# A change to a kernel

A Trainium2 kernel in raw Bass. Each change is traced through the code before it is run; then its result is given, and at the end why.

## The inputs

From the reference program:

~~~python
kernel_name = 'mk_recurrent_d1_jaxref_r8_0e30f8'
~~~

The reference program's inputs, by name, type and shape:

~~~text
L0_attn_x: float32 [4, 512, 256]
L0_attn_Wq: float32 [256, 128]
L0_attn_Wk: float32 [256, 128]
L0_attn_Wkg1: float32 [256, 16]
L0_attn_Wkg2: float32 [16, 128]
L0_attn_bkg2: float32 [128]
L0_attn_Wv: float32 [256, 256]
L0_attn_Wg: float32 [256, 256]
L0_attn_bg: float32 [256]
L0_attn_Wo: float32 [256, 256]
L0_attn_ln1_w: float32 [256]
L0_attn_ln2_w: float32 [256]
L0_attn_W1: float32 [256, 704]
L0_attn_W3: float32 [256, 704]
L0_attn_W2: float32 [704, 256]
L0_ffn_router_w: float32 [16, 256]
L0_ffn_expert_bias: float32 [16]
L0_ffn_gate_proj: float32 [16, 256, 224]
L0_ffn_up_proj: float32 [16, 256, 224]
L0_ffn_down_proj: float32 [16, 224, 256]
~~~

## The kernel

This version passes the check below. Parts that the changes do not touch are left out, as marked.

~~~python
from contextlib import ExitStack
import concourse.bass as bass
from concourse import mybir
F32 = mybir.dt.float32
F32R = mybir.dt.float32r
F16 = mybir.dt.float16
I32 = mybir.dt.int32
U32 = mybir.dt.uint32
ALU = mybir.AluOpType
ACT = mybir.ActivationFunctionType
AX = mybir.AxisListType
P = 128
EPS = 1e-5
RSQRT_MAGIC = 0x5F3759DF
NEG_HALF_MAGIC = RSQRT_MAGIC - 0x400000 + 0x40000000
NEWTON = 3
def sem_chain(eng, sem, base, per=0, it=0, between=None):
    count = [base]
    def step(ins):
        if ins is None:
            return count[0]
        count[0] += 1
        ins.then_inc(sem, 1)
        if between:
            between()
        eng.wait_ge(sem, it * per + count[0])
        return count[0]
    return step
def build_block(nc, x, Wq, Wk, Wkg1, Wkg2, bkg2, Wv, Wg, bg, Wo, ln1_w, ln2_w, W1, W3, W2,
                router_w, expert_bias, gate_proj, up_proj, down_proj, out):
    B, L, D = x.shape
    T = B * L
    NT = T // P
    TPB = L // P
    KC = D // P
    E, _, I = gate_proj.shape
    F = W1.shape[1]
    QK = Wq.shape[1]
    R = Wkg1.shape[1]
    H = 16
    KD = QK // H
    HD = D // H
    DH = HD // KC
    KS = float(HD) ** -0.5
    NORMALIZER = 16.0
    TOP = 4
    SLOT_TILES = -(-(T * TOP // P + E - 1) // 4) * 4
    SLOTS = SLOT_TILES * P
    USED_TILES = (T * TOP + E * (P - 1)) // P
    assert USED_TILES == SLOT_TILES - 1
    PAIR = 2
    FILL_ROWS = 2 * PAIR * P
    FILLS = SLOTS // FILL_ROWS
    assert FILLS * FILL_ROWS == SLOTS and T % P == 0
    ROW = D + 2 + E
    SCALE_C, TOKEN_C, WEIGHT_C = D, D + 1, D + 2
    HK = I // 2
    IC = 2
    assert QK == P and D == 2 * P and B * H * KD * HD == 4 * P * HD and L == 512
    QC, KCOL, ZC, VC, GC = 0, QK, 2 * QK, 3 * QK, 3 * QK + D
    WA = 3 * QK + 2 * D
    FT = [(c * P, min(P, F - c * P)) for c in range((F + P - 1) // P)]
    NF = len(FT)
    FULL = F // P * P
    REST = F - FULL
    assert 2 * REST == P
    HP = [slice(0, P)] * (NF - 1) + [slice(REST, P)]
    xr = x.rearrange("b l d -> (b l) d").rearrange("(t p) d -> p t d", p=P)
    outr = out.rearrange("b l d -> (b l) d").rearrange("(t p) d -> p t d", p=P)
    v_dram = nc.dram_tensor("v_scratch", (B, HD, H, L), F32, kind="Internal").ap()
    rows_dram = nc.dram_tensor("rows_scratch", (SLOTS, ROW), F32, kind="Internal").ap()
    y_dram = [nc.dram_tensor(f"y_scratch{i}", (T + P, D), F32, kind="Internal").ap() for i in range(2)]
    with ExitStack() as ctx:
        def sem(name):
            return ctx.enter_context(nc.semaphore(name))
        def sb(name, shape, dt, scope=ctx):
            return scope.enter_context(nc.sbuf_tensor(name, shape, dt))
# ... lines 78 to 137 left out
        def rsb(name, shape=(P, NT, E), dt=F32):
            return sb(name, list(shape), dt, rt)
# ... lines 140 to 177 left out
        UN = 16
# ... lines 179 to 181 left out
        X = sb("X", [P, UN, ROW], F32)
# ... lines 183 to 191 left out
        turn_ps = ctx.enter_context(nc.psum_tensor("turn_ps", [P, 2, 512], F32))
        mm_ps = ctx.enter_context(nc.psum_tensor("mm_ps", [P, 4, 512], F32))
        sum_ps = ctx.enter_context(nc.psum_tensor("sum_ps", [P, 2, 512], F32))
        PS = T0, T1 = [turn_ps[:, i, :] for i in range(2)]
        M = [mm_ps[:, i, :] for i in range(4)]
        O0, O1 = [sum_ps[:, i, :] for i in range(2)]
        K_BANK, A_BANK = M[3], O1
        SUM_BANKS = [T0, T1] + M + [O0, O1]
        NBANK = 3
        s = {n: sem(n) for n in """
            const_pool const_dve x_in0 x_in1 x_in2 x_in3 wqk_in wv_in wg_in wz_in ln1_in bz_in bg_in late_in stats ln_chain ln_ready
            an_ready anhi_ready anlo_ready xn_ready wk1_t wk1_copied wz_ready rw_t wprep_act wprep_dve w13_in
            wo_in w2_in zero_fill tp_ready proj_ready evac_act evac_dve z_ready zs_ready
            a_ready dve_chain pool_chain act_chain exp_ready m16_ready cum_ready route_ready own_ready own_turned ex_in
            scatter zero_slot zero_row bz_neg wv_mean wv_ready dve_max vt_ready vt_out0 vt_out1 prep_done vr_in0 vr_in1
            k_bank a_bank kv_ready st_ready qs_ready gla_used oT_evac pool_turn act_turn tpo_ready sq_ready
            head_dve on_ready tpb_ready gs_ready og_ready wo_ready xb_ready ms_ready
            row_dve row_rstd an2_ready tpn_ready an2hi_ready an2lo_ready gu_ready sg_ready hf_ready w2_ready xc_ready y_zero ew_ready ewh_ready wd_in xt_ready xh_ready xe_ready eg_ready sl_ready
# ... lines 210 to 216 left out
        def rsqrt_seed(step, r, v, magic=RSQRT_MAGIC):
            step(nc.vector.tensor_scalar(r.bitcast(I32), v.bitcast(I32), 1, None, ALU.logical_shift_right))
            nc_i = nc.vector.tensor_scalar(r.bitcast(I32), r.bitcast(I32), -1.0, float(magic), ALU.mult, ALU.add)
            return nc_i
        def rsqrt_newton_neg(step, r, neg_half_v, t):
            for n in range(NEWTON):
                step(nc.vector.tensor_tensor(t, r, r, ALU.mult))
                step(nc.vector.tensor_tensor(t, t, neg_half_v, ALU.mult))
                ins = nc.vector.scalar_tensor_tensor(out=r, in0=t, scalar=1.5, in1=r, op0=ALU.add, op1=ALU.mult)
                if n < NEWTON - 1:
                    step(ins)
            return ins
# ... lines 229 to 232 left out
        def hk_view(ap, from_hk):
            return ap.rearrange("p (h k) -> p k h", k=KD) if from_hk else ap.rearrange("p (k h) -> p k h", k=KD)
        def qk_view(ap):
            return ap.rearrange("p (w k h) -> p w k h", w=2, k=KD)
        def qk_raw(c):
            return wa_raw[:, c, QC:QC + 2 * QK].rearrange("p (w h k) -> p w k h", w=2, k=KD)
        def dh_view(c, part, col):
            return w_a[:, part, c, col:col + D].rearrange("p (d h) -> p d h", d=HD)
        def dh_raw(c, col):
            return wa_raw[:, c, col:col + D].rearrange("p (h d) -> p d h", d=HD)
        V0_OUT, V1_OUT, Z_OUT, K_OUT, LG_OUT, Q_OUT, G0_OUT, G1_OUT = range(8)
        LOW_PARTS = {V0_OUT: 2 * KC, V1_OUT: 2 * KC, Z_OUT: 3 * KC, K_OUT: 3 * KC, LG_OUT: 3 * KC + 1, Q_OUT: 4 * KC + 1,
                     G0_OUT: 5 * KC + 1, G1_OUT: 5 * KC + 1}
        OUTS = 8
        COLS = {Z_OUT: ZC, K_OUT: KCOL, V0_OUT: VC, V1_OUT: VC + P, Q_OUT: QC, G0_OUT: GC, G1_OUT: GC + P}
        ACT_NTH = {Z_OUT: 1, K_OUT: 2, Q_OUT: 3, G0_OUT: 4, G1_OUT: 5}
        DVE_NTH = {LG_OUT: 1}
        bank_of = lambda p, i: M[(p * OUTS + i) % NBANK]
        STEP_ENDS = [4, 7, 10, 13, 16, 19, 22, 24]
        def outs_at(u):
            return [(1 + m // OUTS, m % OUTS) for m in range(STEP_ENDS[u - 1] if u else 0, STEP_ENDS[u])]
        def turned_before(p, i):
            return p + 1 if i == G0_OUT and p < B - 1 else None
        def triple(pe, out_ap, pairs):
            for n, (lhsT, rhs) in enumerate(pairs):
                last = nc.tensor.matmul(out_ap, lhsT, rhs, start=(n == 0), stop=(n == len(pairs) - 1))
            return last
        U = HD // 2
        SCATTER_FROM = 5
        TOK = lambda b: bass.ds(b * L, L)
        TILES = lambda b, i=0, n=TPB: bass.ds(b * TPB + i, n)
        pair_bc = lambda ap: ap.rearrange("p (a l) -> p a l", a=1).to_broadcast((P, 2, L))
        QUARTER = P // 4
        PER = QUARTER // H
        def value_dim(u, j):
            n = 2 * u + j
            return n // DH * DH + n % 4 * PER + n % DH // 4
        def wait(eng, sem_, value):
            if not isinstance(value, int) or value > 0:
                eng.wait_ge(sem_, value)
        def turns(eng, step_fn):
            batch = lambda i: i if 0 <= i < B else None
            for it in range(1, B + 2):
                for u in range(U):
                    step_fn(batch(it), batch(it - 1), batch(it - 2), u)
        head4 = lambda ap: ap.rearrange("p (t h) -> p t h", t=TPB)
        def attention_over(eng):
            eng.wait_ge(s["xc_ready"], 2 * B + 2)
        GROUPS = SLOT_TILES // UN
        assert GROUPS * UN == SLOT_TILES
        LAST_U = UN - 2
        def expert(eng, t):
            return eng.value_load(tile_expert[0:1, bass.ds(t, 1)], min_val=0, max_val=E - 1)
        PIECES = NT // 2
        TPP = NT // PIECES
# ... lines 288 to 290 left out
        def experts_at(c, u):
            if not isinstance(c, int):
                return ()
            e = (c - B + 2) * U + u - 1
            return (E - 2, E - 1) if e == E - 2 else (e,) if e >= 0 else ()
        block = ctx.enter_context(nc.Block())
        @block.sync
        def _(sp):
            def load_x(c):
                sp.dma_start(xn[:, c * TPB:(c + 1) * TPB, :], xr[:, c * TPB:(c + 1) * TPB, :]).then_inc(xq[c], 16)
# ... lines 301 to 306 left out
            def strided(w, offset, ap):
                return bass.AP(tensor=w.tensor, offset=w.offset + offset, ap=ap)
# ... lines 309 to 327 left out
            sp.dma_start(w2[HP[-1], nfull, :], W2[nfull * P:F]).then_inc(s["w2_in"], 16)
            sp.sem_inc(vt_out[0], 16)
            sp.sem_inc(vt_out[1], 16)
            def store_values(b, c):
                sp.wait_ge(s["vt_ready"], b * 2 + (c + 1))
                sp.dma_start(v_dram[bass.ds(b, 1), c * DH:(c + 1) * DH].rearrange("b d h l -> (b d h) l"),
                             vt[:, c, :]).then_inc(vt_out[c], 16)
            def load_values(b, u):
                if u % 4 == 0:
                    sp.wait_ge(vt_out[u // 4], 16 * (b + 2))
                if b > 0 or u >= 2:
                    sp.wait_ge(s["kv_ready"], b * U + (u + 1))
                for j in range(2):
                    src = v_dram[bass.ds(b, 1), value_dim(u, j)].rearrange("b h l -> (b h) l")
                    sp.dma_start(vrep[:, u % 2, j, :], bass.AP(tensor=src.tensor, offset=src.offset,
                                                               ap=[[0, KD], [L, H], [1, L]])).then_inc(vr_in[u % 2], 16)
# ... lines 344 to 348 left out
            def fill_rows(n):
                for _, i in zip(range(n), fills):
                    sp.dma_start(rows_dram[i * FILL_ROWS:(i + 1) * FILL_ROWS].rearrange("(n p r) c -> p n (r c)", p=P, r=PAIR),
                                 zrow[:, :, :].rearrange("p (a r) c -> p a (r c)", a=1)
                                 .to_broadcast((P, FILL_ROWS // (PAIR * P), PAIR * ROW))).then_inc(s["zero_fill"], 16)
# ... lines 354 to 366 left out
            def load_gate_up(e):
                for i, w in enumerate((gate_proj, up_proj)):
                    sp.dma_start(gu_raw[:, e + 1, :, i * I:(i + 1) * I],
                                 w[e].rearrange("(c p) n -> p c n", p=P)).then_inc(raw_in[e // 2], 16)
            for e in range(E):
                load_gate_up(e)
            def load_down(e0, e1):
                sp.dma_start(wd[:, e0:e1, :, :].rearrange("p e i d -> p (e i) d"),
                             down_proj[e0:e1].rearrange("e (i p) d -> p (e i) d", p=HK)).then_inc(s["wd_in"], 16)
            def load_rows(g, u):
                sp.dma_start(X[:, u, :], rows_dram[bass.ds((g * UN + u) * P, P), :]).then_inc(x_in[u], 16)
# ... lines 378 to 390 left out
            def load_sum(i, c):
                sp.dma_start((ysum, ysum2)[i][c].rearrange("p (t d) -> p t d", t=TPP),
                             y_dram[i].rearrange("(t p) d -> p t d", p=P)[:, c * TPP:(c + 1) * TPP, :])\
                    .then_inc(x_in[PIECES * i + c], 16)
# ... lines 395 to 402 left out
                    load_sum(1, c + PIECES // 2)
            for c in range(PIECES):
                sp.wait_ge(s["out_ready"], c + 1)
                sp.dma_start(outr[:, c * TPP:(c + 1) * TPP, :], ysum[c].rearrange("p (t d) -> p t d", t=TPP))\
                    .then_inc(s["out_done"], 16)
            sp.wait_ge(s["out_done"], 16 * PIECES)
        @block.gpsimd
        def _(pool):
            step = sem_chain(pool, s["pool_chain"], 0)
            step(nc.gpsimd.memset(zrow[:, :, :], 0.0))
            nc.gpsimd.iota(zero_token.bitcast(I32), pattern=[[1, PAIR], [0, 1]], base=0,
                           channel_multiplier=PAIR).then_inc(s["zero_slot"], 1)
            step(nc.gpsimd.iota(rows[:, :, TOKEN_C:TOKEN_C + 1].bitcast(U32), pattern=[[P, NT], [0, 1]], base=0,
                                channel_multiplier=1))
            for m in (ident, ident16):
                step(nc.gpsimd.memset(m[:, :], 0.0))
                step(nc.gpsimd.affine_select(out=m[:, :], in_=m[:, :], compare_op=ALU.not_equal, fill=1.0, base=0,
                                             pattern=[[-1, P]], channel_multiplier=1))
            step(nc.gpsimd.memset(ones16[:, :], 1.0))
            step(nc.gpsimd.affine_select(out=before16[:, :], in_=ones16[:, :], compare_op=ALU.is_gt, fill=0.0, base=0,
                                         pattern=[[1, P]], channel_multiplier=-1))
            step(nc.gpsimd.iota(head_i[:, :], pattern=[[-1, H]], base=H, channel_multiplier=1))
            step(nc.gpsimd.memset(sumk[:, :], 0.0))
            step(nc.gpsimd.memset(restart[:, :, :], 1.0))
            step(nc.gpsimd.memset(restart[:, :, 0:1], 0.0))
            step(nc.gpsimd.memset(one_e[:, :], 1.0))
            step(nc.gpsimd.iota(steps128[:, :, :], pattern=[[0, E], [P, NT]], base=0, channel_multiplier=0,
                                allow_small_or_imprecise_dtypes=True))
            nc.gpsimd.iota(tile_no[:, :], pattern=[[0, 1]], base=0, channel_multiplier=1,
                           allow_small_or_imprecise_dtypes=True).then_inc(s["const_pool"], 1)
            def normed_rows(t):
                nc.gpsimd.tensor_scalar(rows[:, t, 0:D], xn[:, t, :], rsq[:, 1, t:t + 1], shift[:, 1, t:t + 1], ALU.mult,
                                        ALU.add).then_inc(s["an_ready"], 1)
            def decay_sum(p):
                pool.wait_ge(s["z_ready"], p + 1)
                nc.gpsimd.tensor_tensor(zr[:, :], zr[:, :], ze[:, :], ALU.add).then_inc(s["zs_ready"], 1)
            pool.wait_ge(s["ln_ready"], 1)
            for t in range(TPB):
                normed_rows(t)
            decay_sum(0)
            pool.wait_ge(s["ln_ready"], 2)
            for t in range(TPB, 2 * TPB):
                normed_rows(t)
            def product(a, u):
                pool.wait_ge(s["st_ready"], a * 2 * U + (2 * u + 6))
                pool.wait_ge(s["gla_used"], a * U + (u + 1))
                pool.sem_inc(s["pool_turn"], 1)
                nc.gpsimd.tensor_tensor(qs[:, u % 2, :, :], st[:, u % 2, :, :], pair_bc(q_sb[:, TOK(a)]),
                                        ALU.mult).then_inc(s["qs_ready"], 1)
            def mlp_weights(c, part):
                raw = w13_raw[:, c, :]
                if part == 0:
                    step(nc.gpsimd.tensor_scalar(raw, raw, ln2[:, c:c + 1], 1.0, ALU.mult, ALU.mult))
                if part == 1:
                    step(nc.gpsimd.tensor_scalar(w13[:, 0, c, :], raw, 1.0, 1.0, ALU.mult, ALU.mult))
                if part == 2:
                    step(nc.gpsimd.tensor_tensor(w13[:, 1, c, :], raw, w13[:, 0, c, :], ALU.subtract))
            pool.sem_inc(s["qs_ready"], 2)
            pool.wait_ge(s["evac_act"], ACT_NTH[Q_OUT])
            pool.wait_ge(s["w13_in"], 64)
            pool.wait_ge(s["late_in"], 32)
            for u in range(U):
                for p, i in outs_at(u):
                    if i == Z_OUT:
                        decay_sum(p)
                product(0, u)
                if u == 0:
                    pool.wait_ge(s["ln_ready"], 3)
                if u < 2:
                    for t in range((u + 2) * TPB, (u + 3) * TPB):
                        normed_rows(t)
                else:
                    mlp_weights((u - 2) // 3, (u - 2) % 3)
            pool.sem_inc(s["prep_done"], 1)
            scatters = iter([(t, j) for t in range(NT) for j in range(TOP)])
            def scatter(n):
                for _, (t, j) in zip(range(n), scatters):
                    nc.gpsimd.indirect_dma_start(
                        rows_dram, bass.IndirectOffsetOnAxis(ap=slot_u[:, t, j:j + 1], axis=0),
                        rows[:, t, :], None).then_inc(s["scatter"], 16)
            def step_fn(a, b, c, u):
                if a is not None:
                    if u == 0:
                        pool.wait_ge(s["evac_act"], len(ACT_NTH) * a + ACT_NTH[Q_OUT])
                    product(a, u)
                if b == 0 and u == SCATTER_FROM:
                    pool.wait_ge(s["route_ready"], 1)
                    pool.wait_ge(s["zero_fill"], 16 * FILLS)
                if b is not None and (b > 0 or u >= SCATTER_FROM):
                    scatter(2 if b == 0 else 3)
            turns(pool, step_fn)
            pool.wait_ge(s["pool_turn"], U * B)
            pool.wait_ge(s["scatter"], 16 * NT * TOP)
            pool.sem_inc(s["y_slots"], UN)
            pool.wait_ge(s["y_zero"], 16 * U)
            def add_out(g, u):
                pool.wait_ge(s["ye_ready"], g * UN + (u + 3))
                wait(pool, y_out[u % 2], g * (16 * UN // 2) + 16 * (u // 2))
                pool.sem_inc(s["y_slots"], 1)
                nc.gpsimd.indirect_dma_start(
                    y_dram[u % 2], bass.IndirectOffsetOnAxis(ap=X[:, u, TOKEN_C:TOKEN_C + 1].bitcast(U32), axis=0),
                    y[:, u, :], None, compute_op=ALU.add).then_inc(y_out[u % 2], 16)
# ... lines 505 to 512 left out
        def _(act):
# ... lines 514 to 533 left out
            def router_high():
                act.wait_ge(s["rw_t"], 1)
                nc.scalar.activation(rw[:, 0, :, :], RWp, ACT.Copy).then_inc(s["wprep_act"], 1)
            def gate_weights():
                act.wait_ge(s["wg_in"], 16)
                for c in range(KC):
                    nc.scalar.activation(dh_view(c, 0, GC), dh_raw(c, GC), ACT.Copy,
                                         scale=ln1[:, c:c + 1]).then_inc(s["wprep_act"], 1)
            def zero(rows, sem_):
                n, w = rows.shape[0] // P, rows.shape[1]
                act.dma_start(rows.rearrange("(n p) c -> p n c", p=P),
                              zrow[:, 0:1, 0:w].to_broadcast((P, n, w))).then_inc(s[sem_], 16)
            def high_rows(p):
                for c in range(KC):
                    act.wait_ge(s["tp_ready"], p * KC + (c + 1))
                    if p >= 2:
                        act.wait_ge(s["proj_ready"], (p - 1) * OUTS)
                    nc.scalar.activation(anT[:, p % 2, 0, c, :], PS[c], ACT.Copy).then_inc(s["anhi_ready"], 1)
            def decay(p):
                act.wait_ge(s["zs_ready"], p + 1)
                nc.scalar.activation(A_BANK if p == 0 else a_sb[:, TOK(p)], zr[:, :], ACT.Exp,
                                     scale=-1.0 / NORMALIZER).then_inc(s["a_bank"] if p == 0 else s["a_ready"], 1)
            def take_out(p, i):
                if i == LG_OUT:
                    decay(p)
                if i == LG_OUT:
                    return
                act.wait_ge(s["proj_ready"], p * OUTS + (i + 1))
                if i in (V0_OUT, V1_OUT):
                    c = i - V0_OUT
                    act.wait_ge(vt_out[c], 16 * (p + 1))
                    nc.scalar.activation(vt[:, c, :], bank_of(p, i), ACT.Copy).then_inc(s["vt_ready"], 1)
                if i == Z_OUT:
                    nc.scalar.activation(zr[:, :], bank_of(p, i), ACT.Relu, scale=-1.0, bias=bz_neg[:, 0:1])
                    nc.scalar.activation(ze[:, :], bank_of(p, i), ACT.Abs, bias=bz[:, 0:1]).then_inc(s["evac_act"], 1)
                    act.wait_ge(s["evac_act"], len(ACT_NTH) * p + 1)
                    nc.scalar.activation(ze[:, :], ze[:, :], ACT.Exp, scale=-1.0).then_inc(s["act_chain"], 1)
                    act.wait_ge(s["act_chain"], p + 1)
                    nc.scalar.activation(ze[:, :], ze[:, :], ACT.Ln, bias=1.0).then_inc(s["z_ready"], 1)
                if i == K_OUT and p == 0:
                    nc.scalar.activation(K_BANK, bank_of(p, i), ACT.Copy).then_inc(s["evac_act"], 1)
                    act.sem_inc(s["k_bank"], 1)
                if i == K_OUT and p > 0:
                    nc.scalar.activation(k_sb[:, TOK(p)], bank_of(p, i), ACT.Copy).then_inc(s["evac_act"], 1)
                if i == Q_OUT:
                    nc.scalar.activation(q_sb[:, TOK(p)], bank_of(p, i), ACT.Copy).then_inc(s["evac_act"], 1)
                if i in (G0_OUT, G1_OUT):
                    c = i - G0_OUT
                    nc.scalar.activation(g_sb[:, c, TOK(p)], bank_of(p, i), ACT.Identity,
                                         bias=bgT[:, c:c + 1]).then_inc(s["evac_act"], 1)
            def fill_bank(bank, src, a, ready):
                nc.scalar.activation(bank, src[:, TOK(a)], ACT.Copy).then_inc(s[ready], 1)
            def value_half(a, half):
                act.wait_ge(s["gla_used"], a * U + (2 + (8 if half else 4)))
                wait(act, s["tpo_ready"], a * 2)
                nc.scalar.activation(oT[:, half, :], O0, ACT.Copy).then_inc(s["oT_evac"], 1)
            act.sem_inc(s["oT_evac"], 2)
            high_rows(0)
            router_high()
            take_out(0, V0_OUT)
            gate_weights()
            act.wait_ge(s["bz_neg"], 1)
            act.wait_ge(s["bg_in"], 16 * KC)
            for i in range(V1_OUT, OUTS):
                take_out(0, i)
            act.wait_ge(s["zero_row"], 1)
            high_rows(1)
            for u in range(U):
                for p, i in outs_at(u):
                    if turned_before(p, i):
                        high_rows(turned_before(p, i))
                    take_out(p, i)
                for t in (2 * u, 2 * u + 1):
                    act.wait_ge(s["an_ready"], t + 1)
                    nc.scalar.activation(xn[:, t, :], xn[:, t, :], ACT.Identity, scale=rsq[:, 0, t:t + 1],
                                         bias=shift[:, 0, t:t + 1]).then_inc(s["xn_ready"], 1)
                if u == 4:
                    value_half(0, 0)
            act.wait_ge(s["evac_act"], len(ACT_NTH) * B)
            act.wait_ge(s["a_ready"], B - 1)
            def next_banks(a):
                act.wait_ge(s["kv_ready"], (a + 1) * U + 2)
                fill_bank(K_BANK, k_sb, a + 1, "k_bank")
                act.wait_ge(s["st_ready"], (a + 1) * 2 * U + 4)
                fill_bank(A_BANK, a_sb, a + 1, "a_bank")
# ... lines 619 to 623 left out
            nc.scalar.preload_act_table(ACT.Silu)
            act.sem_inc(s["xh_ready"], 2)
            def rows_high(g, u):
                act.wait_ge(s["xt_ready"], g * UN + (u + 1))
                if not (isinstance(g, int) and g == 0 and u < 2):
                    act.wait_ge(s["eg_ready"], g * UN + (u + 1))
                nc.scalar.activation(xT[:, u % 2, 0, :, :].rearrange("p c n -> p (c n)"), PS[u % 2][:, 0:KC * P],
                                     ACT.Copy).then_inc(s["xh_ready"], 1)
            def gate_silu(c, m):
                act.wait_ge(s["gu_ready"], c * 2 * NF + (2 * m + 1))
                act.wait_ge(s["hf_ready"], c * NF + (m + 1))
                nc.scalar.activation(sg[HP[m], m % 2, :], M[2 * m % NBANK][0:FT[m][1], :], ACT.Silu).then_inc(s["sg_ready"], 1)
            def step_fn(a, b, c, u):
# ... lines 637 to 641 left out
                if b is not None:
# ... lines 643 to 649 left out
                    if u == 2:
                        wait(act, s["wo_ready"], b * 2)
                        act.sem_inc(s["act_turn"], 1)
                        nc.scalar.activation(gs[:, :, :], g_sb[:, :, TOK(b)], ACT.Silu).then_inc(s["gs_ready"], 1)
                    if u == 6:
                        for t in range(TPB):
                            if t % 2 == 0:
                                act.wait_ge(s["xb_ready"], b * 2 + (t // 2 + 1))
                                act.sem_inc(s["act_turn"], 1)
                            nc.scalar.activation(on[:, t, :], xn[:, TILES(b, t, 1), :].rearrange("p a d -> p (a d)"), ACT.Square,
                                                 accum_out=grow[3][:, t:t + 1]).then_inc(s["ms_ready"], 1)
                    if u == 7:
                        act.wait_ge(s["row_rstd"], b + 1)
                        wait(act, s["tpn_ready"], b * KC)
                        act.sem_inc(s["act_turn"], 1)
                        for t in range(TPB):
                            nc.scalar.activation(an2[:, t, :], xn[:, TILES(b, t, 1), :].rearrange("p a d -> p (a d)"), ACT.Copy,
# ... lines 667 to 686 left out
            attention_over(act)
            act.sem_inc(s["he_ready"], 2)
            act.sem_inc(s["ye_ready"], 2)
            def tile_silu(g, u):
                t = g * UN
                act.wait_ge(s["eg_ready"], t + (u + 3))
                act.wait_ge(s["hm_ready"], t + (u + 1))
                nc.scalar.activation(sl[:, u % 2, :], M[u % 2][:, 0:I], ACT.Silu, scale=X[:, u, SCALE_C:SCALE_C + 1])\
                    .then_inc(s["sl_ready"], 1)
            def tile_rest(g, u):
                t = g * UN
                act.wait_ge(s["ht_ready"], t + (u + 3))
                act.wait_ge(s["dn_ready"], t + (u + 1))
                nc.scalar.activation(hT[:, u % 2, :, :], M[2 + u % 2][0:HK, 0:IC * P].rearrange("p (i n) -> p i n", i=IC),
                                     ACT.Copy).then_inc(s["he_ready"], 1)
            def tile_out(g, u):
                t = g * UN
                e = expert(act, t + u)
                act.wait_ge(s["dn_ready"], t + (u + 3))
                act.wait_ge(s["y_slots"], g * UN + (u + 3))
                act.sem_inc(s["act_turn3"], 1)
                nc.scalar.activation(y[:, u, :], sum_ps[:, u % 2, 0:D], ACT.Copy, scale=X[:, u, bass.ds(e + WEIGHT_C, 1)])\
                    .then_inc(s["ye_ready"], 1)
# ... lines 710 to 733 left out
        def _(dve):
            step = sem_chain(dve, s["dve_chain"], 0)
            mean, var = mv[:, :, 0], mv[:, :, 1]
            def statistics(c):
                dve.wait_ge(xq[c], 16)
                for t in range(c * TPB, (c + 1) * TPB):
                    nc.vector.bn_stats(bst[:, t, :], xn[:, t, :]).then_inc(s["stats"], 1)
            def scales(t0, t1, stats):
                ts = slice(t0, t1)
                dve.wait_ge(s["stats"], stats)
                for t in range(t0, t1):
                    nc.vector.bn_aggr(mv[:, t, :], bst[:, t, :]).then_inc(s["stats"], 1)
                dve.wait_ge(s["stats"], stats + (t1 - t0))
                nc.vector.tensor_scalar(nhalf[:, 0, ts], var[:, ts], -0.5, -0.5 * EPS, ALU.mult, ALU.add)\
                    .then_inc(s["ln_chain"], 1)
                step(nc.vector.tensor_scalar(nhalf[:, 1, ts], var[:, ts], -0.5 * (1.0 + EPS), -0.5 * EPS * EPS, ALU.mult, ALU.add))
                step(rsqrt_seed(step, rsq[:, :, ts], nhalf[:, :, ts], NEG_HALF_MAGIC))
                step(rsqrt_newton_neg(step, rsq[:, :, ts], nhalf[:, :, ts], rsq_t[:, :, ts]))
                step(nc.vector.scalar_tensor_tensor(
                    out=shift[:, :, ts], in0=rsq[:, :, ts], scalar=-1.0,
                    in1=mv[:, ts, 0:1].rearrange("p t a -> p a t").to_broadcast((P, 2, t1 - t0)), op0=ALU.mult, op1=ALU.mult))
                dve.sem_inc(s["ln_ready"], 1)
            def row_scales(t0, t1):
                ts = slice(t0, t1)
                step(nc.vector.tensor_tensor(ctmp[:, ts], rsq[:, 0, ts], rsq[:, 1, ts], ALU.mult))
                step(nc.vector.scalar_tensor_tensor(
                    out=rows[:, ts, SCALE_C:SCALE_C + 1].rearrange("p t a -> p (t a)"), in0=ctmp[:, ts], scalar=-2.0,
                    in1=nhalf[:, 1, ts], op0=ALU.mult, op1=ALU.mult))
            statistics(0)
            scales(0, TPB, TPB)
            dve.wait_ge(s["wk1_t"], 1)
            nc.vector.tensor_copy(wk1T[:, :, :], WK1p).then_inc(s["wk1_copied"], 1)
# ... lines 766 to 774 left out
            def qk_low(w):
                for c in range(KC):
                    dve.wait_ge(s["wprep_act"], c + 1)
                    nc.vector.scalar_tensor_tensor(out=qk_view(w_a[:, 1, c, QC:QC + 2 * QK])[:, w], in0=qk_raw(c)[:, w],
                                                   scalar=ln1[:, c:c + 1], in1=qk_view(w_a[:, 0, c, QC:QC + 2 * QK])[:, w],
                                                   op0=ALU.mult, op1=ALU.subtract).then_inc(s["wprep_dve"], 1)
            def dh_low(col, before):
                for c in range(KC):
                    dve.wait_ge(s["wprep_act"], before + c + 1)
                    nc.vector.scalar_tensor_tensor(out=dh_view(c, 1, col), in0=dh_raw(c, col), scalar=ln1[:, c:c + 1],
                                                   in1=dh_view(c, 0, col),
                                                   op0=ALU.mult, op1=ALU.subtract).then_inc(s["wprep_dve"], 1)
            def decay_low():
                dve.wait_ge(s["wprep_act"], 2 * KC)
                for c in range(KC):
                    nc.vector.scalar_tensor_tensor(out=hk_view(w_a[:, 1, c, ZC:ZC + QK], False), in0=hk_view(Zp[:, c, :], True),
                                                   scalar=ln1[:, c:c + 1], in1=hk_view(w_a[:, 0, c, ZC:ZC + QK], False),
                                                   op0=ALU.mult, op1=ALU.subtract).then_inc(s["wprep_dve"], 1)
            def router_low():
                dve.wait_ge(s["wprep_act"], 3 * KC + 1)
                nc.vector.tensor_tensor(rw[:, 1, :, :], RWp, rw[:, 0, :, :], ALU.subtract).then_inc(s["wprep_dve"], 1)
            def low_rows(p):
                for c in range(KC):
                    dve.wait_ge(s["anhi_ready"], p * KC + (c + 1))
                    nc.vector.tensor_tensor(anT[:, p % 2, 1, c, :], PS[c], anT[:, p % 2, 0, c, :],
                                            ALU.subtract).then_inc(s["anlo_ready"], 1)
            def take_out(p, i):
                if i not in DVE_NTH:
                    return
                dve.wait_ge(s["proj_ready"], p * OUTS + (i + 1))
                if i == LG_OUT:
                    ts = slice(p * TPB, (p + 1) * TPB)
                    nc.vector.tensor_tensor(lg[:, ts, :], bank_of(p, i)[:, 0:TPB * E].rearrange("p (t e) -> p t e", e=E),
                                            rows[:, ts, SCALE_C:SCALE_C + 1].to_broadcast((P, TPB, E)),
                                            ALU.mult).then_inc(s["evac_dve"], 1)
            qk_low(1)
            dh_low(VC, 2 * KC)
            low_rows(0)
            decay_low()
            router_low()
            qk_low(0)
            dve.wait_ge(s["bz_in"], 16)
            nc.vector.tensor_scalar(bz_neg[:, :], bz[:, :], -1.0, None, ALU.mult).then_inc(s["bz_neg"], 1)
            dh_low(GC, 3 * KC + 1)
            row_scales(0, TPB)
            take_out(0, LG_OUT)
            dve.wait_ge(s["const_pool"], 1)
            step(nc.vector.tensor_scalar(head_m[:, :], head_i[:, :], H - 1, None, ALU.bitwise_and))
            nc.vector.tensor_scalar(sumk[:, P - H:P], head_m[:, :], 0.0, KS, ALU.is_equal, ALU.mult).then_inc(s["const_dve"], 1)
            dve.wait_ge(s["zero_slot"], 1)
            nc.vector.tensor_scalar(zero_token.bitcast(I32), zero_token.bitcast(I32), P - 1, T, ALU.bitwise_and,
                                    ALU.bitwise_or).then_inc(s["zero_row"], 1)
            statistics(1)
            scales(TPB, 2 * TPB, 3 * TPB)
            low_rows(1)
            dve.sem_inc(s["kv_ready"], 2)
            dve.sem_inc(s["st_ready"], 4)
            def recurrence(a, u):
                r = u % 2
                dve.wait_ge(vr_in[r], a * 16 * U + 32 * (u // 2 + 1))
                dve.wait_ge(s["st_ready"], a * 2 * U + (2 * u + 2))
                if u == 0:
                    dve.wait_ge(s["k_bank"], a + 1)
                nc.vector.tensor_tensor(kv[:, r, :, :], vrep[:, r, :, :], pair_bc(K_BANK),
                                        ALU.mult).then_inc(s["kv_ready"], 1)
                yield
                dve.wait_ge(s["kv_ready"], a * U + (u + 3))
                dve.wait_ge(s["qs_ready"], a * U + (u + 1))
                if u == 0:
                    dve.wait_ge(s["a_bank"], a + 1)
                for j in range(2):
                    nc.vector.tensor_tensor_scan(st[:, r, j, :], A_BANK, kv[:, r, j, :], 0.0,
                                                 ALU.mult, ALU.add).then_inc(s["st_ready"], 1)
                    if j == 0:
                        yield
            FIRST = U
            BESIDE = 4
            for u in range(FIRST):
                for _ in recurrence(0, u):
                    pass
                if u == 0:
                    row_scales(TPB, 2 * TPB)
                    statistics(2)
                    statistics(3)
                if u == 1:
                    scales(2 * TPB, NT, 6 * TPB)
                    row_scales(2 * TPB, NT)
                for p, i in outs_at(u):
                    if turned_before(p, i):
                        low_rows(turned_before(p, i))
                    take_out(p, i)
            def recurrences_beside_routing():
                for u in range(BESIDE):
                    yield from recurrence(1, u)
                    yield
            beside = recurrences_beside_routing()
            step = sem_chain(dve, s["dve_chain"], step(None), between=lambda: next(beside, None))
            dve.wait_ge(s["proj_ready"], OUTS * B)
            dve.wait_ge(s["evac_dve"], len(DVE_NTH) * B)
            step(nc.vector.tensor_tensor(lg[:, :, :], lg[:, :, :],
                                         eb[:, :].rearrange("p (a e) -> p a e", a=1).to_broadcast((P, NT, E)), ALU.add))
            for t in range(NT):
                nc.vector.max(m8[:, t, :], lg[:, t, :]).then_inc(s["dve_max"], 1)
            dve.wait_ge(s["dve_max"], NT)
            un = lambda ap: ap.rearrange("p (t a) -> p t a", a=1).to_broadcast((P, NT, E))
            flat = lambda ap: ap.rearrange("p t e -> p (t e)")
            nc.vector.tensor_tensor(prod[:, :, :], lg[:, :, :], m8[:, :, 0:1].to_broadcast((P, NT, E)),
                                    ALU.subtract).then_inc(s["ex_in"], 1)
            v4 = m8[:, :, TOP - 1:TOP].to_broadcast((P, NT, E))
            step(nc.vector.tensor_tensor(gt[:, :, :], lg[:, :, :], v4, ALU.is_gt))
            step(nc.vector.tensor_tensor(eq[:, :, :], lg[:, :, :], v4, ALU.is_equal))
            step(nc.vector.tensor_reduce(need[:, :], gt[:, :, :], AX.X, ALU.add))
            step(nc.vector.tensor_scalar(need[:, :], need[:, :], -1.0, float(TOP), ALU.mult, ALU.add))
            step(nc.vector.tensor_tensor_scan(flat(eqc[:, :, :]), flat(restart[:, :, :]), flat(eq[:, :, :]), 0.0,
                                              ALU.mult, ALU.add))
            step(nc.vector.tensor_tensor(eqc[:, :, :], eqc[:, :, :], un(need[:, :]), ALU.is_le))
            step(nc.vector.tensor_tensor(eq[:, :, :], eq[:, :, :], eqc[:, :, :], ALU.mult))
            step(nc.vector.tensor_tensor(Msel[:, :, :], gt[:, :, :], eq[:, :, :], ALU.add))
            nc.vector.tensor_copy(M16[:, :, :], Msel[:, :, :]).then_inc(s["m16_ready"], 1)
            dve.wait_ge(s["exp_ready"], 1)
            step(nc.vector.tensor_tensor(wgt[:, :, :], ex[:, :, :], Msel[:, :, :], ALU.mult))
            step(nc.vector.tensor_reduce(sm[:, :], wgt[:, :, :], AX.X, ALU.add))
            step(nc.vector.reciprocal(sm[:, :], sm[:, :]))
            step(nc.vector.tensor_tensor(rows[:, :, WEIGHT_C:ROW], wgt[:, :, :], un(sm[:, :]), ALU.mult))
            dve.wait_ge(s["cum_ready"], 1)
            CUM = M[0][:, 0:NT * E].rearrange("p (t e) -> p t e", e=E)
            TOT = M[0][:, NT * E:2 * NT * E].rearrange("p (t e) -> p e t", e=E)
# ... lines 902 to 919 left out
            def own_tiles():
                step = sem_chain(dve, s["tile_chain"], 0)
                step(nc.vector.tensor_tensor(owner[:, :], ntc[:, :], tile_no[:, :].to_broadcast((P, E)), ALU.is_le))
                step(nc.vector.tensor_reduce(own[:, :], owner[:, :], AX.X, ALU.add))
                nc.vector.tensor_scalar(own[:, :], own[:, :], float(E - 1), None, ALU.min).then_inc(s["own_ready"], 1)
            def name_tiles():
                dve.wait_ge(s["own_turned"], 1)
                nc.vector.tensor_copy(tile_expert[:, :], M[3][0:1, 0:SLOT_TILES]).then_inc(s["tiles_named"], 1)
# ... lines 928 to 930 left out
            for c in range(2):
                dve.wait_ge(vt_out[c], 16 * (B + 1))
            dve.sem_inc(s["hf_ready"], 2)
            dve.sem_inc(s["xc_ready"], 2)
            def split_low(c, u):
                for e in experts_at(c, u - 1):
                    dve.wait_ge(s["ewh_ready"], e + 1)
                    nc.vector.tensor_tensor(w_gu[:, e, 1, :, :], gu_raw[:, e + 1, :, :], w_gu[:, e, 0, :, :],
                                            ALU.subtract).then_inc(s["ew_ready"], 1)
            dve.sem_inc(s["xe_ready"], 2)
            def rows_out(g, u):
                dve.wait_ge(s["xh_ready"], g * UN + (u + 3))
                nc.vector.tensor_tensor(xT[:, u % 2, 1, :, :].rearrange("p c n -> p (c n)"), PS[u % 2][:, 0:KC * P],
                                        xT[:, u % 2, 0, :, :].rearrange("p c n -> p (c n)"), ALU.subtract).then_inc(s["xe_ready"], 1)
            def gated(c, m):
                up = M[(2 * m + 1) % NBANK] if m < NF - 1 else M[2 * m % NBANK]
                dve.wait_ge(s["sg_ready"], c * NF + (m + 1))
                dve.wait_ge(s["gu_ready"], c * 2 * NF + (2 * m + 2))
                if m == 0:
                    dve.wait_ge(s["w2_ready"], c * 2 + 2)
                nc.vector.tensor_tensor(h_mlp[HP[m], m, :], up[HP[m], :], sg[HP[m], m % 2, :],
                                        ALU.mult).then_inc(s["hf_ready"], 1)
            AHEAD = {0: (0, 1), 1: (2,), 2: (3,), 3: ()}
            def add_mlp(c):
                for i in range(2):
                    dve.wait_ge(s["w2_ready"], c * 2 + (i + 3))
                    xt = xn[:, TILES(c, 2 * i, 2), :].rearrange("p t d -> p (t d)")
                    nc.vector.tensor_tensor(xt, M[(2 * NF - 1 + i) % NBANK], xt, ALU.add).then_inc(s["xc_ready"], 1)
# ... lines 959 to 1023 left out
            attention_over(dve)
            dve.sem_inc(s["hm_ready"], 2)
            def hidden(g, u):
                dve.wait_ge(s["sl_ready"], g * UN + (u + 1))
                dve.wait_ge(s["ht_ready"], g * UN + (u + 1))
                nc.vector.scalar_tensor_tensor(out=h[:, u % 2, :], in0=M[u % 2][:, I:2 * I], scalar=X[:, u, SCALE_C:SCALE_C + 1],
                                               in1=sl[:, u % 2, :], op0=ALU.mult, op1=ALU.mult).then_inc(s["hm_ready"], 1)
            def tiles(g, last):
                for u in range(LAST_U + 1 if last else UN):
                    if not (last and u >= LAST_U - 1):
                        rows_out(g + (u + 2) // UN, (u + 2) % UN)
                    if not (last and u == LAST_U):
                        hidden(g + (u + 1) // UN, (u + 1) % UN)
# ... lines 1037 to 1048 left out
        def _(pe):
# ... lines 1050 to 1060 left out
            last.then_inc(s["wz_ready"], 1)
            pe.sem_inc(s["gla_used"], 2)
            pe.sem_inc(s["w2_ready"], 2)
            def turn_rows(p):
                wait(pe, s["anlo_ready"], p * KC)
                for t in range(TPB):
                    pe.wait_ge(s["an_ready"], p * TPB + (t + 1))
                    for c in range(KC):
                        last = nc.tensor.transpose(PS[c][:, t * P:(t + 1) * P], rows[:, p * TPB + t, c * P:(c + 1) * P], ident[:, :])
                        if t == TPB - 1:
                            last.then_inc(s["tp_ready"], 1)
            def project(p, i):
# ... lines 1073 to 1076 left out
                q, before = divmod(p * OUTS + i - NBANK, OUTS)
                if q >= 0 and before in ACT_NTH:
                    pe.wait_ge(s["evac_act"], len(ACT_NTH) * q + ACT_NTH[before])
                if q >= 0 and before in DVE_NTH:
                    pe.wait_ge(s["evac_dve"], len(DVE_NTH) * q + DVE_NTH[before])
# ... lines 1082 to 1094 left out
            def read_out(a, u):
                pe.wait_ge(s["qs_ready"], a * U + (u + 3))
                if u % 4 == 0:
                    pe.wait_ge(s["oT_evac"], a * 2 + (u // 4 + 2))
                for j in range(2):
                    dd = value_dim(u, j) % DH
                    rows_at, off = dd // PER * QUARTER, P - H - dd % PER * H
                    last = nc.tensor.matmul(O0[rows_at:rows_at + QUARTER, :], sumk[:, off:off + QUARTER], qs[:, u % 2, j, :],
                                            start=(dd % PER == 0), stop=(dd % PER == PER - 1), tile_position=(0, rows_at))
                last.then_inc(s["gla_used"], 1)
# ... lines 1105 to 1117 left out
            def transpose_rows(g, u):
                pe.wait_ge(x_in[u], 16 * (g + 1))
                pe.wait_ge(s["xe_ready"], g * UN + (u + 1))
                for n in range(KC):
                    last = nc.tensor.transpose(PS[u % 2][:, n * P:(n + 1) * P], X[:, u, n * P:(n + 1) * P], ident[:, :])
                last.then_inc(s["xt_ready"], 1)
            def w2_products(c, u):
                if isinstance(c, int) and c == B - 1 and u == 6:
                    pe.wait_ge(s["an2lo_ready"], KC * B)
                    transpose_rows(0, 0)
                    transpose_rows(0, 1)
                pe.wait_ge(s["hf_ready"], c * NF + (NF + 2))
                for t in (2 * (u - NF), 2 * (u - NF) + 1):
                    last = triple(pe, M[(2 * NF - 1 + u - NF) % NBANK][:, (t % 2) * D:(t % 2 + 1) * D],
                                  [(h_mlp[HP[m], m, t * P:(t + 1) * P], w2[HP[m], m, :]) for m in range(NF)])
                last.then_inc(s["w2_ready"], 1)
# ... lines 1134 to 1151 left out
            def step_fn(a, b, c, u):
                if a == 1 and u == 2:
                    pe.wait_ge(s["m16_ready"], 1)
                    pe.wait_ge(s["evac_act"], len(ACT_NTH) * B)
                    sel = M16[:, :, :].rearrange("p t e -> p (t e)")
                    nc.tensor.matmul(M[0][:, 0:NT * E], before16[:, :], sel, start=True, stop=True)
# ... lines 1158 to 1204 left out
            attention_over(pe)
            pe.sem_inc(s["eg_ready"], 2)
            pe.sem_inc(s["ht_ready"], 2)
            pe.sem_inc(s["dn_ready"], 2)
            def gate_up(g, u, e):
                pe.wait_ge(s["ew_ready"], e + 1)
                pe.wait_ge(s["xe_ready"], g * UN + (u + 3))
                pe.wait_ge(s["hm_ready"], g * UN + (u + 1))
                triple(pe, M[u % 2][:, 0:2 * I],
                       [(xT[:, u % 2, hl, kc, :], w_gu[:, bass.ds(e, 1), wl, kc, :].rearrange("p a n -> p (a n)"))
                        for kc in range(KC) for hl, wl in ((0, 0), (0, 1), (1, 0))]).then_inc(s["eg_ready"], 1)
            def transpose_hidden(g, u):
                pe.wait_ge(s["hm_ready"], g * UN + (u + 3))
                pe.wait_ge(s["he_ready"], g * UN + (u + 1))
                for i in range(IC):
                    last = nc.tensor.transpose(M[2 + u % 2][0:HK, i * P:(i + 1) * P], h[:, u % 2, i * HK:(i + 1) * HK], ident[:, :])
                last.then_inc(s["ht_ready"], 1)
            def down(g, u, e):
                pe.wait_ge(s["he_ready"], g * UN + (u + 3))
                pe.wait_ge(s["ye_ready"], g * UN + (u + 1))
                triple(pe, sum_ps[:, u % 2, 0:D],
                       [(hT[:, u % 2, i, :], wd[:, bass.ds(e, 1), i, :].rearrange("p a n -> p (a n)")) for i in range(IC)])\
                    .then_inc(s["dn_ready"], 1)
# ... lines 1228 to 1251 left out
            def add_piece(i, c):
                pe.wait_ge(x_in[PIECES * i + c], 16 * GROUPS + 16)
                ins = nc.tensor.matmul(SUM_BANKS[c], ident[:, :], (ysum, ysum2)[i][c], start=(i == 1), stop=(i == 0))
                if i == 0:
                    ins.then_inc(s["ysum_ready"], 1)
# ... lines 1257 to 1262 left out
_INS = [f"L0_attn_{n}" for n in ("x", "Wq", "Wk", "Wkg1", "Wkg2", "bkg2", "Wv", "Wg", "bg", "Wo", "ln1_w", "ln2_w",
                                 "W1", "W3", "W2")] + \
       [f"L0_ffn_{n}" for n in ("router_w", "expert_bias", "gate_proj", "up_proj", "down_proj")]
_OUTS = [((4, 512, 256), "float32")]
def kernel(**inputs):
# ... lines 1268 to 1273 left out
    for name in _INS:
        a = _np.ascontiguousarray(inputs[name])
        arrays[f"in_{name}_dram"] = a
        args.append(nc.dram_tensor(f"in_{name}_dram", a.shape, _mybir.dt.from_np(a.dtype), kind="ExternalInput").ap())
    for i, (shape, dtype) in enumerate(_OUTS):
        dt = _mybir.dt.from_np(_np.dtype(dtype))
        args.append(nc.dram_tensor(f"out_{i}_dram", shape, dt, kind="ExternalOutput").ap())
# ... lines 1281 to 1284 left out
~~~

## The check

Each version is built for the chip and then run in the instruction-level simulator with its race detector on. The run must end, and the outputs must be finite and agree with the reference within bounds. A version can fail by a data race, a semaphore race, a deadlock, NaN or inf, wrong values, a read of memory that it has not written, or a refusal by the build. The simulator fills memory that was never written with NaN and refuses most reads of bytes that still belong to an earlier tile.

## Change 1, to the kernel above

~~~diff
--- before.py
+++ after.py
@@ -439,10 +439,10 @@
             pool.wait_ge(s["ln_ready"], 1)
             for t in range(TPB):
                 normed_rows(t)
-            decay_sum(0)
             pool.wait_ge(s["ln_ready"], 2)
             for t in range(TPB, 2 * TPB):
                 normed_rows(t)
+            decay_sum(0)
             def product(a, u):
                 pool.wait_ge(s["st_ready"], a * 2 * U + (2 * u + 6))
                 pool.wait_ge(s["gla_used"], a * U + (u + 1))
@@ -815,8 +815,12 @@
             qk_low(0)
             dve.wait_ge(s["bz_in"], 16)
             nc.vector.tensor_scalar(bz_neg[:, :], bz[:, :], -1.0, None, ALU.mult).then_inc(s["bz_neg"], 1)
+            statistics(1)
+            scales(TPB, 2 * TPB, 3 * TPB)
             dh_low(GC, 3 * KC + 1)
             row_scales(0, TPB)
+            statistics(2)
+            statistics(3)
             take_out(0, LG_OUT)
             dve.wait_ge(s["const_pool"], 1)
             step(nc.vector.tensor_scalar(head_m[:, :], head_i[:, :], H - 1, None, ALU.bitwise_and))
@@ -824,9 +828,7 @@
             dve.wait_ge(s["zero_slot"], 1)
             nc.vector.tensor_scalar(zero_token.bitcast(I32), zero_token.bitcast(I32), P - 1, T, ALU.bitwise_and,
                                     ALU.bitwise_or).then_inc(s["zero_row"], 1)
-            statistics(1)
-            scales(TPB, 2 * TPB, 3 * TPB)
-            low_rows(1)
+            row_scales(TPB, 2 * TPB)
             dve.sem_inc(s["kv_ready"], 2)
             dve.sem_inc(s["st_ready"], 4)
             def recurrence(a, u):
@@ -853,10 +855,7 @@
                 for _ in recurrence(0, u):
                     pass
                 if u == 0:
-                    row_scales(TPB, 2 * TPB)
-                    statistics(2)
-                    statistics(3)
-                if u == 1:
+                    low_rows(1)
                     scales(2 * TPB, NT, 6 * TPB)
                     row_scales(2 * TPB, NT)
                 for p, i in outs_at(u):
~~~

### Trace

1. Hunks in order.
   - Pool prologue: `decay_sum(0)` moves behind the `ln_ready` 2 wait and `normed_rows(4..7)`. It touches `zr`, `ze`, `z_ready`, `zs_ready`, `an_ready`.
   - DVE prologue: `statistics(1)` and `scales(TPB, 2 * TPB, 3 * TPB)` move up behind `bz_neg`; `statistics(2)`, `statistics(3)` move up behind `row_scales(0, TPB)`. They touch `xq[1..3]`, `bst`, `mv`, `nhalf`, `rsq`, `shift`, `stats`, `ln_ready`.
   - DVE before the recurrence: `low_rows(1)` leaves and `row_scales(TPB, 2 * TPB)` arrives (`ctmp`, `rows` column SCALE_C).
   - DVE loop: at u == 0, `low_rows(1)` (PS banks, `anT`, `anlo_ready`) and the last `scales` and `row_scales`; the u == 1 branch is gone.

2. Constants: L = 512, B = 4, D = 256, so T = 2048, NT = 16, TPB = 4, KC = 2; HD = 16, U = 8.

3. Are the `stats` counts still right? `statistics(0)` gives 4; `scales(0,4,4)` adds 4 to reach 8. `statistics(1)` gives 12, and `scales(4,8,12)` waits for 12, then 16. `statistics(2)` and `(3)` give 24, and `scales(8,16,24)` waits for 24, then 32. Each threshold is the full total issued so far, so no later increment can stand in for an earlier one. `ln_ready` still rises 1, 2, 3 in the same order.

4. Can the later `decay_sum(0)` close a cycle? ACT's `decay(0)` waits `zs_ready` 1. Pool reaches that after `ln_ready` 2. DVE raises `ln_ready` 2 after `bz_neg` and `xq[1]`. Ahead of it stand `low_rows(0)`, `router_low` (needing `wprep_act` 3*KC+1 from `router_high`) and `qk_low(0)`, none needing `decay(0)`. In the old DVE place, `scales(1)` followed `take_out(0, LG_OUT)`; it now precedes it, so the chain got shorter on that side. The chain ends at a DMA.

5. Does `zr`/`ze` live long enough? The next writer is ACT's `take_out(1, Z_OUT)`, behind `decay(0)` on ACT, which waits `zs_ready`. Pool's read is complete by then.

6. Is DVE stuck in its prologue? `dh_low(GC)` waits on `gate_weights`, which needs only V0 and `wg_in`. `take_out(0, LG_OUT)` waits `proj_ready` 5; bank M[1] was V1's, taken by ACT before. `statistics(2)` and `(3)` wait `xq[2]`, `xq[3]`; the call sites of `load_x` are left out, but `load_x` itself holds no wait and nothing printed makes these loads depend on DVE.

7. `row_scales(4,8)` reads `rsq` and `nhalf` of tiles 4..7. `scales(1)` waits out their chain through `step` earlier on DVE. Its SCALE_C column is disjoint from Pool's `rows[:, t, 0:D]` and from TOKEN_C. The logits of p = 1 read it at u = 1, later on DVE.

8. The main question: does `recurrence(0, 0)` need anything that `low_rows(1)` feeds? Its waits:
   - `vr_in[0]` >= 32, from SP after the batch 0 values are stored;
   - `st_ready` >= 2, where DVE has added 4;
   - `k_bank` 1 and `a_bank` 1, from ACT before its `high_rows(1)`;
   - `kv_ready` >= 3, which is 2 plus its own product;
   - `qs_ready` >= 1, where Pool adds 2 after tiles 4..7.
   None of these comes from a projection of p = 1, so `low_rows(1)` is reached.

9. After that, PE projections of p = 1 can run. ACT takes V0, V1, Z, K (m 0..3 of `outs_at(0)`), Pool's `decay_sum(1)` gets `z_ready` 2, then `product(0, 0)` gets `st_ready` 6 and `gla_used` 1. DVE's own `outs_at(0)` holds no LG. At u = 1, `qs_ready` >= 2 is met by the initial 2; `outs_at(1)` is LG, Q, G0, with `low_rows(2)` before G0. At u = 2, `qs_ready` 3 is `product(0, 0)`. The last trip, m 22..23, has G0 of p = 3, for which `turned_before` returns None.

10. Can PS be overwritten before the later `low_rows(1)`? `turn_rows(2)` waits `anlo_ready` 2*KC = 4, exactly its second increment. DVE reads PS[c] only after `anhi_ready` 2+c+1, so ACT has left that bank. The recurrence reads M[3] and O1, other banks. `anT[:, 1, 1]` has no earlier reader.

11. Is the earlier `scales(8,16)` safe? Its slices of `nhalf`, `rsq`, `shift` are new. Pool reads `rsq` and `shift` after `ln_ready` 3, and ACT overwrites `xn` of a tile only after `an_ready`, which follows the statistics.

12. Forecast: no fault is found. The riskiest access is the deferred PS read in `low_rows(1)`, held by `wait(pe, s["anlo_ready"], p * KC)` in `turn_rows`. What remains uncertain is the left-out PE order and SP load order.

Verdict before the run: it passes the check (chance of passing: 88 in 100).

### Result

The version failed with a data race.

~~~text
PsumBankConflict: PSUM bank conflict (core 0): DVE READ(mm_ps) and the earlier Activation WRITE(mm_ps) both use PSUM bank 5, partitions 0-31, and nothing orders them: the earlier instruction is Activation instruction #22 and engine DVE is only synchronized with Activation instructions through #20.
Prior Instruction I-1269 : ACT Activation wait:S[proj_ready]>=4 out=[dt.float32@mm_ps_set+1536:[[2048, 128], [1, 512]]] in=[dt.float32@mm_ps_set:[[2048, 128], [1, 512]], 0, 1, 0] func=ActivationFunctionType.Copy  update:S[evac_act]++1
Current Instruction I-3283 : DVE TensorTensor wait:S[k_bank]>=1 out=[dt.float32@kv_set:[[2048, 128], [1, 1024]]] in=[dt.float32@vrep_set:[[2048, 128], [1, 1024]], dt.float32@mm_ps_set+1536:[[2048, 128], [0, 2], [1, 512]]] op=AluOpType.mult  update:S[kv_ready]++1
~~~

## Trying a fix

The message pairs the DVE product of `recurrence(0, 0)`, which reads `K_BANK` (`M[3]`, offset 3*512 = 1536), with ACT's copy into it. That copy is ACT instruction #22; DVE is ordered only through #20. The copy raises `evac_act` on completion, but `k_bank` comes from a separate `act.sem_inc`, which the sequencer may execute while the copy is in flight. Trace step 8 took `k_bank` 1 for completion. Before the change, `low_rows(1)` hid this: its `anhi_ready` waits follow later ACT work. Moving that call behind `recurrence(0, 0)` exposed it. `k_bank` must follow the copy's own completion: the Z Abs makes `evac_act` 1, the K copy 2. Waiting on ACT mends the signal itself and keeps the move. `a_bank` and `fill_bank` attach their increments to the writes.

~~~diff
--- before.py
+++ after.py
@@ -573,4 +573,5 @@
                 if i == K_OUT and p == 0:
                     nc.scalar.activation(K_BANK, bank_of(p, i), ACT.Copy).then_inc(s["evac_act"], 1)
+                    act.wait_ge(s["evac_act"], ACT_NTH[K_OUT])
                     act.sem_inc(s["k_bank"], 1)
                 if i == K_OUT and p > 0:
~~~

ACT now raises `k_bank` only after `evac_act` reaches 2, which the Z Abs and the K copy supply themselves, so the DVE read is ordered and the wait cannot deadlock. Later `evac_act` increments are issued after the wait on the same engine, and no count changes. `A_BANK` already has a completion signal. The remaining risk is another ordering that the early `low_rows(1)` supplied to left-out code; the printed waits show none. Chance of passing: 88 in 100.

The patched version passed the check.

The patched version passed, which confirms that raising `k_bank` after the copy's own completion closes the race and that the run ends; it was not run on a chip. The patch cures the fault and keeps every moved line. It gives up ACT's freedom to issue past the K copy of batch 0. A wait by DVE for `evac_act` 2 before the first `kv` product would order the read too.

## Why change 1 failed

The PSUM page of the Trainium skill decides: a semaphore operation is a sequencer instruction, and the sequencer waits only until earlier work is dispatched, so its increment does not signal completion. Before the change, `anhi_ready` 3 and 4, attached to the activations of `high_rows(1)`, protected the read, since ACT's strict FIFO runs them after the K copy.

A chip is exposed too: DVE could read what the bank held before the copy or, by the same page, collide with the write (error 1004). Whether the timing would hit it was not run.

The trace in hindsight. Step 8 stopped short: "`k_bank` 1 and `a_bank` 1, from ACT before its `high_rows(1)`." That is true of where the increments stand, but the step asked only whether the waits would be met, never whether `k_bank` shows that the copy has finished. It also lists `a_bank` among the waits without separating it: in `recurrence` that wait follows the `kv` product, so it cannot order that read.

Step 10 says that the recurrence reads `M[3]` and O1, "other banks", but never asks who writes `M[3]` and what orders it. Step 1 notes that `low_rows(1)` leaves; no step listed the `anhi_ready` waits that left the front of the recurrence with it. Step 12 named the PS read as riskiest and so missed this one. The counts in steps 3, 9 and 10 hold.

To carry over. When a block with waits moves behind a consumer, check which completion-attached increments still order that consumer's accesses. A bare `sem_inc` after an engine instruction does not prove that the instruction has completed, unless the engine first waits for that completion, as in the patch, or executes an explicit drain.
